# A change to a kernel

A Trainium2 kernel in raw Bass. Each change is traced through the code before it is run; then its result is given, and at the end why.

## The inputs

From the reference program:

~~~python
kernel_name = 'mk_seq_postln_d4_jaxref_r8_fc1d3a'
~~~

The reference program's inputs, by name, type and shape:

~~~text
L0_attn_x: float32 [4, 512, 128]
L0_attn_w_qkv: float32 [128, 384]
L0_attn_ln_w: float32 [128]
L0_attn_w_proj: float32 [128, 128]
L0_ffn_router_weight: float32 [16, 128]
L0_ffn_e_bias: float32 [16]
L0_ffn_gate_w: float32 [16, 64, 128]
L0_ffn_up_w: float32 [16, 64, 128]
L0_ffn_down_w: float32 [16, 128, 64]
L0_ffn_sh_gate_w: float32 [128, 128]
L0_ffn_sh_up_w: float32 [128, 128]
L0_ffn_sh_down_w: float32 [128, 128]
L1_attn_Wq: float32 [24, 128]
L1_attn_Wk: float32 [24, 128]
L1_attn_Wv: float32 [128, 128]
L1_attn_Wo: float32 [128, 128]
L1_attn_scale: float32 []
L1_ffn_w_g: float32 [128, 8]
L1_ffn_c_fc: float32 [8, 128, 512]
L1_ffn_c_proj: float32 [8, 512, 128]
L2_attn_w_aq: float32 [128, 8, 128]
L2_attn_w_ak: float32 [128, 8, 128]
L2_attn_w_av: float32 [128, 8, 128]
L2_attn_w_ao: float32 [8, 128, 128]
L2_ffn_positions: int32 [128]
L2_ffn_theta: float32 [32]
L2_ffn_gamma1: float32 [128]
L2_ffn_gamma2: float32 [128]
L2_ffn_q_w: float32 [128, 1024]
L2_ffn_q_b: float32 [1024]
L2_ffn_k_w: float32 [128, 1024]
L2_ffn_k_b: float32 [1024]
L2_ffn_v_w: float32 [128, 1024]
L2_ffn_v_b: float32 [1024]
L2_ffn_o_w: float32 [1024, 128]
L2_ffn_o_b: float32 [128]
L2_ffn_router_w: float32 [128, 31]
L2_ffn_router_b: float32 [31]
L2_ffn_sh_w1: float32 [128, 128]
L2_ffn_sh_b1: float32 [128]
L2_ffn_sh_w2: float32 [128, 128]
L2_ffn_sh_b2: float32 [128]
L2_ffn_re_w1: float32 [31, 128, 128]
L2_ffn_re_b1: float32 [31, 128]
L2_ffn_re_w2: float32 [31, 128, 128]
L2_ffn_re_b2: float32 [31, 128]
L3_attn_W_in: float32 [512, 128]
L3_attn_conv_w: float32 [256, 1, 4]
L3_attn_conv_b: float32 [256]
L3_attn_W_gates: float32 [512, 256]
L3_attn_b_gates: float32 [512]
L3_attn_forget_base: float32 [256]
L3_attn_W_out: float32 [128, 256]
L3_attn_gamma1: float32 [128]
L3_attn_gamma2: float32 [128]
L3_attn_W_grow: float32 [512, 128]
L3_attn_W_shrink: float32 [128, 256]
L3_ffn_task_ids: int32 [4]
L3_ffn_gw1: float32 [128, 256]
L3_ffn_gb1: float32 [256]
L3_ffn_gw2: float32 [256, 8]
L3_ffn_gb2: float32 [8]
L3_ffn_We1: float32 [8, 128, 256]
L3_ffn_be1: float32 [8, 256]
L3_ffn_We2: float32 [8, 256, 128]
L3_ffn_be2: float32 [8, 128]
L3_ffn_Ws1: float32 [128, 256]
L3_ffn_bs1: float32 [256]
L3_ffn_Ws2: float32 [256, 128]
L3_ffn_bs2: float32 [128]
~~~

## The kernel

This version passes the check below. Parts that the changes do not touch are left out, as marked.

~~~python
from contextlib import ExitStack
import numpy as np
import concourse.bass as bass
from concourse import mybir
F32 = mybir.dt.float32
BF16 = mybir.dt.bfloat16
U32 = mybir.dt.uint32
F32R = mybir.dt.float32r
ACT = mybir.ActivationFunctionType
ALU = mybir.AluOpType
AX = mybir.AxisListType
P = 128
B = 4
T = 512
N = B * T
NT = N // P
QT = T // P
NEG = -1.0e30
EXPERTS = 8
CAPACITY = int(2 * 1.25 * N / EXPERTS)
# ... lines 21 to 23 left out
def cols(c, n=T):
    return bass.ds(c * n, n)
class Stage:
    def __init__(self, core, name):
        self.core, self.nc, self.name = core, core.nc, name
# ... lines 29 to 36 left out
    def sb(self, name, shape, dtype=F32):
        return self.ctx.enter_context(self.nc.sbuf_tensor(f"{self.name}_{name}", shape, dtype))
    def sem(self, name):
        self.sems.append(self.nc.alloc_semaphore(f"{self.name}_{name}"))
        return self.sems[-1]
class Steps:
    def __init__(self, engine, sem, base=0):
        self.engine, self.sem, self.base, self.n = engine, sem, base, 0
# ... lines 45 to 49 left out
    def sync(self, sp):
        pass
    def tensor_early(self, pe):
        pass
    def tensor(self, pe, out_ready):
        pass
    def scalar(self, act):
        pass
    def vector(self, dve, b):
        pass
class Core:
    def __init__(self, nc, ctx, dram):
        self.nc, self.dram = nc, dram
        self.spent = []
        def sb(name, shape, dtype=F32):
            return ctx.enter_context(nc.sbuf_tensor(name, shape, dtype))
        self.x = sb("x_fm", [P, N])
        self.sum = sb("sum_fm", [P, N])
        self.psum = ctx.enter_context(nc.psum_tensor("psum", [P, 8, T], F32))
        self.ident = sb("ident", [P, P])
# ... lines 70 to 74 left out
        self.maskb = sb("maskb", [P, P], BF16)
# ... lines 76 to 79 left out
    core.spent = []
def keep_busy(core, pe, bank, n):
    for _ in range(n):
        core.nc.tensor.matmul(core.psum[:, bank, 0:T // 2], core.mean_w[:], core.rope_tables[:, 0, 0:T // 2], start=True, stop=True)
# ... lines 84 to 90 left out
    tables, scale = core.rope_tables, 64 ** -0.5
# ... lines 92 to 98 left out
        ident_loaded, angles_loaded, consts_loaded, tiles_ready, reduced, sin_ready, dve_step = (st.sem(n) for n in (
            "ident_loaded", "angles_loaded", "consts_loaded", "tiles_ready", "reduced", "sin_ready", "dve_step"))
# ... lines 101 to 118 left out
            def _(pe):
                pe.wait_ge(ident_loaded, 16)
                for b in range(B):
                    pe.wait_ge(x_loaded[b], 16)
                    for q in range(QT):
                        last = nc.tensor.transpose(core.psum[:, b, q * P:(q + 1) * P], xt[:, b * QT + q, :], core.ident[:])
                    last.then_inc(tiles_ready, 1)
            @block.scalar
            def _(act):
                for b in range(B):
                    act.wait_ge(tiles_ready, b + 1)
                    nc.scalar.activation(core.x[:, cols(b)], core.psum[:, b, :], ACT.Copy)
                act.wait_ge(reduced, 1)
                nc.scalar.activation(sin, ang[:], ACT.Sin).then_inc(sin_ready, 1)
                nc.scalar.activation(sin_h[:], ang[:], ACT.Sin, scale=0.5).then_inc(sin_ready, 1)
# ... lines 134 to 155 left out
        self.core, self.nc, self.src, self.dst, self.center, self.eps_col, self.gamma, self.src_ready = core, core.nc, src, dst, center, eps_col, gamma, src_ready
# ... lines 157 to 162 left out
    def wait(self, engine, b):
        engine.wait_ge(self.out_ready, b + 1)
# ... lines 165 to 177 left out
        to = self.sq[:, b % 2, :]
# ... lines 179 to 201 left out
    def __init__(self, core, first, second=None, ahead=None):
        self.core, self.first, self.second, self.ahead = core, first, second, ahead or Ahead()
        self.last = second or first
        self.wait = self.last.wait
    def sync(self, sp):
        self.ahead.sync(sp)
    def gpsimd(self, pool):
        if self.second is not None:
            for b in range(B):
                self.second.square(pool, self.core.nc.gpsimd, b)
# ... lines 212 to 259 left out
        head = Head(core, Norm(core, st, name, src, dst, center=True, eps_col=0), ahead=ahead)
        with core.nc.Block() as block:
            @block.sync
            def _(sp):
                head.sync(sp)
            @block.tensor
            def _(pe):
                head.tensor(pe)
            @block.scalar
            def _(act):
                head.scalar(act)
            @block.vector
            def _(dve):
                head.vector(dve)
class StoreFront(Ahead):
    def __init__(self, core, st):
        self.core = core
# ... lines 277 to 280 left out
        nc, core = self.core.nc, self.core
# ... lines 282 to 291 left out
    def vector(self, dve, b):
        if b >= 1:
            self.copy(dve, b - 1)
        if b == B - 1:
            self.copy(dve, b)
    def sync(self, sp):
        for b in range(B):
            sp.wait_ge(self.tiles_out, b + 1)
            sp.dma_start(self.out[:, b * QT:(b + 1) * QT, :], self.xt[:, b * QT:(b + 1) * QT, :]).then_inc(self.stored, 16)
        sp.wait_ge(self.stored, 16 * B)
# ... lines 302 to 312 left out
    def sync(self, sp):
        sp.dma_start(self.wqkv[:], self.dram["l0_wqkv"]).then_inc(self.loaded, 16)
        sp.dma_start(self.wmask[:], self.dram["c_wmask"]).then_inc(self.loaded, 16)
        sp.dma_start(self.vecs[:, 0:1], self.dram["l0_lnw"]).then_inc(self.loaded, 16)
        sp.dma_start(self.vecs[:, 1:5], self.dram["c_headmask"]).then_inc(self.loaded, 16)
        sp.dma_start(self.wproj[:], self.dram["l0_wproj"]).then_inc(self.loaded, 16)
def window_attention(core):
    nc, dram = core.nc, core.dram
    G, HG, W = 4, 4, 4
    L = 32
# ... lines 323 to 337 left out
        p_t = st.sb("p_t", [P, G, QT * HG * L])
# ... lines 339 to 499 left out
                def transpose(c, g):
                    dve.wait_ge(p_ready, G * c + g + 1)
                    nc.vector.transpose(p_t[:, g, :], p_sb[:, g, :]).then_inc(pt_ready, 1)
# ... lines 503 to 539 left out
SENT = -3.0e38
HIT = 3.0e38
PLACES = 4
# ... lines 543 to 546 left out
        self.core, self.x, self.resid = core, x, resid
        self.act_func, self.n_slots, self.ring, self.tiles, self.glu = act_func, n_slots, ring, tiles, glu
# ... lines 549 to 556 left out
        self.w_hi, self.w_lo = (st.sb(f"w_{n}", [P, ring, w_cols], F32R) for n in ("hi", "lo"))
        self.x_hi, self.x_lo = (st.sb(f"x_{n}", [P, N], F32R) for n in ("hi", "lo"))
        self.acc = [core.psum[:, 4 + b, :] for b in range(B)]
        self.w_loaded = [st.sem(f"w{r}_loaded") for r in range(ring)]
        self.x_rounded, self.w_rounded, self.w_split = (st.sem(n) for n in ("x_rounded", "w_rounded", "w_split"))
# ... lines 562 to 571 left out
    def round_x(self, act, head):
        for b in range(B):
            head.wait(act, b)
            self.core.nc.scalar.activation(self.x_hi[:, cols(b)], self.x[:, cols(b)], ACT.Copy).then_inc(self.x_rounded, 1)
# ... lines 576 to 587 left out
    up, tiles, ring, glu, n_slots = ex.up, ex.tiles, ex.ring, ex.glu, ex.n_slots
# ... lines 589 to 597 left out
        hi, lo = (st.sb(n, [P, PLACES, T], F32R) for n in ("hi", "lo"))
# ... lines 599 to 727 left out
                    return {} if ex.b1 is None else {"bias": ex.b1[:, s * tiles + t:s * tiles + t + 1]}
# ... lines 729 to 807 left out
        self.core, self.ex, self.x, self.n_experts = core, ex, x, n_experts
        self.KT = 2 if hid_dram is not None else 1
        self.rw = st.sb("rw", [P, self.KT, n_experts])
        self.bias = st.sb("bias", [P, n_experts])
# ... lines 812 to 825 left out
    def sync(self, sp):
        for to, of in self.loads:
            sp.dma_start(to, of).then_inc(self.loaded, 16)
        for s in range(self.ex.ring):
            self.ex.load_weights(sp, s)
    def tensor(self, pe, out_ready):
        if self.hw is None:
            pe.wait_ge(self.loaded, 16 * len(self.loads))
            for b in range(B):
                pe.wait_ge(out_ready, b + 1)
                for t in range(b * QT, (b + 1) * QT):
                    last = self.core.nc.tensor.matmul(self.logits[:, t, :], self.x[:, t * P:(t + 1) * P], self.rw[:, 0, :], start=True, stop=True)
            last.then_inc(self.logits_ready, 1)
# ... lines 839 to 841 left out
    rw, bias, logits, loaded, logits_ready, loads = front.rw, front.bias, front.logits, front.loaded, front.logits_ready, front.loads
# ... lines 843 to 845 left out
        scores = st.sb("scores", [P, NT, E])
# ... lines 847 to 849 left out
        mask = st.sb("mask", [P, NT, E])
# ... lines 851 to 870 left out
            def _(sp):
                head.sync(sp)
            @block.gpsimd
            def _(pool):
                for s in range(ex.ring):
                    ex.split_weights(pool, s)
                ex.split_x(pool)
# ... lines 878 to 1032 left out
    return Norm(core, st, name, core.sum, core.x, center=True, eps_col=0, **places)
# ... lines 1034 to 1039 left out
        front = RouterFront(core, st, ex, x=core.x, w_dram=d["l0_router"], n_experts=16, bias_dram=d["l0_ebias"], table=([P, 2, 16], d["c_tri"]))
        head = Head(core, layer_norm(core, st, "n0a"), ahead=front)
# ... lines 1042 to 1045 left out
        self.core = core
# ... lines 1047 to 1051 left out
        self.w1_hi, self.w1_lo = (st.sb(f"w1_{n}", [P, EXPERTS, T], F32R) for n in ("hi", "lo"))
# ... lines 1053 to 1060 left out
        for to, name in ((self.rw, "l1_router"), (self.counts, "c_counts"), (self.slot_base, "c_slotbase"), (self.home, "c_home")):
# ... lines 1062 to 1072 left out
    def tensor(self, pe, out_ready):
        pe.wait_ge(self.consts_loaded, 4 * 16)
        for b in range(B):
            pe.wait_ge(out_ready, b + 1)
            for t in range(b * QT, (b + 1) * QT):
                last = self.core.nc.tensor.matmul(self.logits[:, t, :], self.core.x[:, t * P:(t + 1) * P], self.rw[:], start=True, stop=True)
        last.then_inc(self.logits_ready, 1)
def capacity_router(core, front, head, rows, slots, chosen):
    nc = core.nc
    E = EXPERTS
# ... lines 1083 to 1094 left out
            def _(sp):
                head.sync(sp)
            @block.gpsimd
            def _(pool):
                pool.wait_ge(front.consts_loaded, 4 * 16)
                nc.gpsimd.tensor_copy(rows[:, :, :, P:P + 1].bitcast(U32), front.home[:].unsqueeze(3))
                for b in range(B):
                    pool.wait_ge(first_rows, b + 1)
                    tiles = slice(b * QT, (b + 1) * QT)
                    nc.gpsimd.tensor_copy(rows[:, tiles, 1, 0:P], rows[:, tiles, 0, 0:P])
# ... lines 1105 to 1167 left out
def capacity_experts(core, front, rows, slots, chosen, w1_hi, w1_lo):
    nc, dram = core.nc, core.dram
    E = EXPERTS
    J = CAPACITY // P
    HALF = 3
# ... lines 1173 to 1178 left out
        x_hi, x_lo = (st.sb(f"x_{n}", [P, 2, CAPACITY], F32R) for n in ("hi", "lo"))
# ... lines 1180 to 1183 left out
        (sent_first, sent, turned, x_rounded, x_split, hid_psum, hid_ready, out_psum, out_ready, returned, joined) = (st.sem(n) for n in (
            "sent_first", "sent", "turned", "x_rounded", "x_split", "hid_psum", "hid_ready", "out_psum", "out_ready", "returned", "joined"))
        (all_rounded, all_split, shares_ready, weight_ready, weight_psum, weight_copied, all_hid_psum, all_hid_ready, all_out_psum, weighed, added) = (
            st.sem(n) for n in ("all_rounded", "all_split", "shares_ready", "weight_ready", "weight_psum", "weight_copied", "all_hid_psum",
                                "all_hid_ready", "all_out_psum", "weighed", "added"))
# ... lines 1189 to 1324 left out
                def round_x(i):
                    for c in range(2):
                        act.wait_ge(turned, 2 * i + c + 1)
                        nc.scalar.activation(x_hi[:, i % 2, bass.ds(firsts[c], widths[c])], x_bank[c], ACT.Copy).then_inc(x_rounded, 1)
# ... lines 1329 to 1420 left out
        front = RouterFront(core, st, ex, x=core.x, w_dram=d["l3_router"], n_experts=8, bias_dram=d["l3_rbias"], hid_dram=d["l3_gw1"],
                            hid_bias_dram=d["l3_gb1"], more_loads=[(b1[:], d["l3_b1"]), (b2[:], d["l3_b2"])])
        head = Head(core, layer_norm(core, st, "n3a"), ahead=front)
        router(core, "r3", "softmax_top", front, head, top=2, gates_t=gt, ex=ex)
        experts(core, "e3", ex)
def rope_attention(core, name, front, head, *, x, heads):
    nc = core.nc
    G = 8
    NU = B * G
    RING = 5
    AHEAD = 2
    biased = front.v_bias is not None
    w, w_loaded, tables, tables_loaded, v_bias, o_bias = front.w, front.w_loaded, front.tables, front.tables_loaded, front.v_bias, front.o_bias
    merged = heads == 1
    dv = P // heads
    half = dv // 2
    halves = [(lo, lo + half if lo // half % 2 == 0 else lo - half) for lo in range(0, P, half)]
    order = (3, 0, 2, 1)
    per_unit = QT * heads
    n_items = NU * per_unit
    steps = NU * QT
    qk_cols = P + 1 if biased else P
    v_at, o_at = 2 * qk_cols, 2 * qk_cols + P
    copy_on_dve = [(j % 2 == 0 if heads == 2 else order[j % QT] in (3, 0)) for j in range(n_items)]
# ... lines 1445 to 1448 left out
    with Stage(core, name) as st:
        raw, swapped, rot = (st.sb(n, [P, 2, T]) for n in ("raw", "swapped", "rot"))
        qs, ks = (st.sb(n, [P, 3, T]) for n in "qk")
        vs = st.sb("v", [P, 4, QT, P])
        wvo = st.sb("wvo", [P, G, P]) if merged else None
        w_hi, w_lo = (st.sb(f"w_{n}", [P, G, 2, P], F32R) for n in ("hi", "lo"))
        x_hi, x_lo = (st.sb(f"x_{n}", [P, N], F32R) for n in ("hi", "lo"))
        w_rounded, w_split, x_rounded, x_split = (st.sem(n) for n in ("w_rounded", "w_split", "x_rounded", "x_split"))
# ... lines 1457 to 1465 left out
        cos_ready = [st.sem(f"{n}_cos_ready") for n in "qk"]
# ... lines 1467 to 1471 left out
        mask_zeroed, mask_set = st.sem("mask_zeroed"), st.sem("mask_set")
        ring = [core.psum[:, k, :] for k in range(RING)]
        misc = [core.psum[:, RING + k, :] for k in range(2)]
# ... lines 1475 to 1477 left out
        with nc.Block() as block:
# ... lines 1479 to 1518 left out
            def _(pe):
                def project_q(V):
# ... lines 1521 to 1534 left out
                def project_k(V):
# ... lines 1536 to 1550 left out
                def prepare():
# ... lines 1552 to 1562 left out
                def scores(K):
# ... lines 1564 to 1575 left out
                def transpose(K, h):
                    j, q = K * heads + h, order[K % QT]
                    pe.wait_ge(probs_ready, j + 1)
                    for k in range(q + 1):
                        last = nc.tensor.transpose(ring[j % RING][:, k * P:(k + 1) * P], probs[:, j % 4, k * P:(k + 1) * P], core.ident[:])
                    last.then_inc(pt_psum, 1)
                def values(U, key_tiles):
# ... lines 1583 to 1592 left out
                    for k in key_tiles:
                        for h in range(heads):
                            d = slice(h * dv, (h + 1) * dv)
                            stationary = vs[:, b, k, :] if merged else vs[:, U % 4, k, d]
                            last = nc.tensor.matmul(misc[1][d, k * P:T], stationary, p_t[:, U % 2, h, k, k * P:T], start=k == 0, stop=k == QT - 1,
                                                    skip_group_check=True)
# ... lines 1599 to 1617 left out
                def between(U, slot):
# ... lines 1619 to 1662 left out
            def _(act):
                def unrotated(V, j):
# ... lines 1665 to 1669 left out
                    at = (j + 1) * qk_cols - 1
                    bias = {"bias": w[:, g, at:at + 1]} if biased else {}
                    nc.scalar.activation(raw[:, j, :], misc[j], ACT.Identity, **bias).then_inc(raw_ready[j], 1)
                def exponential(K):
# ... lines 1674 to 1676 left out
                    for j, h in step_items(K):
# ... lines 1678 to 1680 left out
                        nc.scalar.activation(probs[:, j % 4, 0:(q + 1) * P], ring[j % RING][:, 0:(q + 1) * P], ACT.Exp, scale=-1.0,
                                             bias=nmax[:, j % 8:j % 8 + 1], accum_out=rsum[:, U % 2, q, h:h + 1]).then_inc(probs_ready, 1)
                def copy_t(K):
# ... lines 1684 to 1696 left out
                def round_w(g):
                    act.wait_ge(w_loaded[g], 16)
                    pair = w[:, g, 0:2 * qk_cols].rearrange("p (j n) -> p j n", j=2)[:, :, 0:P]
                    nc.scalar.activation(w_hi[:, g, :, :], pair, ACT.Copy).then_inc(w_rounded, 1)
                def round_x(b):
                    head.wait(act, b)
                    nc.scalar.activation(x_hi[:, cols(b)], x[:, cols(b)], ACT.Copy).then_inc(x_rounded, 1)
# ... lines 1704 to 1727 left out
            def _(dve):
                def cosine(V, j):
                    dve.wait_ge(raw_ready[j], V + 1)
                    if V >= 1:
                        dve.wait_ge(qk_ready, 2 * V - 1 + j)
                    nc.vector.tensor_tensor(rot[:, j, :], raw[:, j, :], tables[:, 2 * j, :], ALU.mult).then_inc(cos_ready[j], 1)
                def copy_v(V):
# ... lines 1735 to 1738 left out
                    bias = v_bias[:, g * P:(g + 1) * P].unsqueeze(1).to_broadcast([P, QT, P])
                    nc.vector.tensor_tensor(vs[:, V % 4, :, :], misc[0].rearrange("p (t d) -> p t d", d=P), bias, ALU.add).then_inc(v_ready, 1)
                def prepare():
                    for k, to in enumerate([vs[:, b, :, :].rearrange("p t d -> p (t d)") for b in range(B)]
                                           + [wvo[:, 4 * k:4 * k + 4, :].rearrange("p g d -> p (g d)") for k in range(2)]):
                        dve.wait_ge(prep_psum, k + 1)
                        nc.vector.tensor_copy(to, (ring + [acc])[k]).then_inc(prep_done, 1)
                def maximum(K, which=slice(None)):
                    q = order[K % QT]
                    for j, h in step_items(K)[which]:
# ... lines 1749 to 1752 left out
                        nc.vector.tensor_tensor_reduce(s, s, mask[:, (QT - 1 - q) * P:], scale=-1.0, scalar=-SENT, op0=ALU.add, op1=ALU.min,
                                                       accum_out=nmax[:, j % 8:j % 8 + 1]).then_inc(max_ready, 1)
                def copy_t(K):
                    U, q = K // QT, order[K % QT]
                    for j, h in step_items(K):
                        if copy_on_dve[j]:
# ... lines 1759 to 1761 left out
                            nc.vector.tensor_copy(p_t[:, U % 2, h, 0:q + 1, q * P:(q + 1) * P],
                                                  ring[j % RING][:, 0:(q + 1) * P].rearrange("p (k n) -> p k n", n=P)).then_inc(copied_dve, 1)
                def inverse_sums(U):
                    dve.wait_ge(probs_ready, per_unit * (U + 1))
                    if U >= 2:
                        dve.wait_ge(wide_ready, U - 1)
                    nc.vector.reciprocal(rinv[:, U % 2, :, :], rsum[:, U % 2, :, :]).then_inc(rinv_ready, 1)
                def normalise(U):
                    dve.wait_ge(values_done, heads * (U + 1))
                    dve.wait_ge(r_copied, U + 1)
                    if U >= 2:
                        dve.wait_ge(out_done, U - 1)
                    nc.vector.tensor_tensor(y[:, U % 2, :], misc[1], r_sb[:], ALU.mult).then_inc(y_ready, 1)
                def add_out(b):
                    dve.wait_ge(out_done, (b + 1) * G)
                    if biased:
                        nc.vector.scalar_tensor_tensor(core.sum[:, cols(b)], acc, o_bias[:], x[:, cols(b)], ALU.add, ALU.add).then_inc(sum_done, 1)
                    else:
                        nc.vector.tensor_tensor(core.sum[:, cols(b)], acc, x[:, cols(b)], ALU.add).then_inc(sum_done, 1)
                def low_w(g):
                    dve.wait_ge(w_rounded, g + 1)
                    pair = w[:, g, 0:2 * qk_cols].rearrange("p (j n) -> p j n", j=2)[:, :, 0:P]
                    nc.vector.tensor_tensor(w_lo[:, g, :, :], pair, w_hi[:, g, :, :].bitcast(F32), ALU.subtract).then_inc(w_split, 1)
                def low_x(b):
                    dve.wait_ge(x_rounded, b + 1)
                    nc.vector.tensor_tensor(x_lo[:, cols(b)], x[:, cols(b)], x_hi[:, cols(b)].bitcast(F32), ALU.subtract).then_inc(x_split, 1)
                nc.vector.memset(mask[:], 0.0).then_inc(mask_zeroed, 1)
                dve.wait_ge(mask_zeroed, 1)
                nc.vector.tensor_copy(mask[:, T - P:T], core.maskb[:]).then_inc(mask_set, 1)
                head.vector(dve)
                dve.wait_ge(mask_set, 1)
                low_x(0)
                for g in range(AHEAD + 1):
                    low_w(g)
                dve.wait_ge(tables_loaded, 32 if biased else 16)
                for V in range(AHEAD):
                    cosine(V, 0)
                    if merged:
                        cosine(V, 1)
                    else:
                        copy_v(V)
                if merged:
                    prepare()
                maximum(0)
                for K in range(steps):
                    U, n = K // QT, K % QT
                    if K + 1 == steps:
                        copy_t(K)
                    elif heads == 2 and n == QT - 1:
                        maximum(K + 1, slice(0, 1))
                        copy_t(K)
                        maximum(K + 1, slice(1, 2))
                    else:
                        maximum(K + 1)
                        copy_t(K)
                    if n == 0 and U >= 1:
                        inverse_sums(U - 1)
                    if n == 0 and U >= 2 and (U - 1) % G == 0:
                        add_out((U - 1) // G - 1)
                    if n == 1 and U + AHEAD < NU:
                        cosine(U + AHEAD, 0)
                        if merged:
                            cosine(U + AHEAD, 1)
                        else:
                            copy_v(U + AHEAD)
                    if n == 1 and U + AHEAD + 1 < G:
                        low_w(U + AHEAD + 1)
                    if n == 1 and 1 <= U < B:
                        low_x(U)
                    if n == 2 and U >= 1:
                        normalise(U - 1)
# ... lines 1833 to 1838 stand in the diff
        self.w_dram, self.table_dram, self.v_bias_dram, self.o_bias_dram = w_dram, table_dram, v_bias_dram, o_bias_dram
        qk_cols = P + 1 if biased else P
        self.w = st.sb(f"{name}_w", [P, self.G, 2 * qk_cols + 2 * P])
        self.tables = tables if tables is not None else st.sb(f"{name}_tables", [P, 4, T])
        self.v_bias = st.sb(f"{name}_v_bias", [P, self.G * P]) if biased else None
        self.o_bias = st.sb(f"{name}_o_bias", [P, 1]) if biased else None
        self.w_loaded = [st.sem(f"{name}_w{g}_loaded") for g in range(self.G)]
        self.tables_loaded = st.sem(f"{name}_tables_loaded")
    def sync(self, sp):
        sp.dma_start(self.w[:, 0, :], self.w_dram[0]).then_inc(self.w_loaded[0], 16)
        if self.table_dram is not None:
            sp.dma_start(self.tables[:], self.table_dram).then_inc(self.tables_loaded, 16)
        if self.v_bias is not None:
            sp.dma_start(self.v_bias[:], self.v_bias_dram.partition_broadcast(P)).then_inc(self.tables_loaded, 16)
            sp.dma_start(self.o_bias[:], self.o_bias_dram).then_inc(self.tables_loaded, 16)
        for g in range(1, self.G):
            sp.dma_start(self.w[:, g, :], self.w_dram[g]).then_inc(self.w_loaded[g], 16)
def attn2(core):
# ... lines 1857 to 1863 stand in the diff
        high = st.sb("high", [P, 4, T], BF16)
        rest = st.sb("rest", [P, 4, T])
        middle = st.sb("middle", [P, 4, T], BF16)
        (proj_ready, high_ready, rest_ready, middle_ready, parts_dve, parts_pool, v_psum, v_zero, v_ones) = (
            st.sem(n) for n in ("proj_ready", "high_ready", "rest_ready", "middle_ready", "parts_dve", "parts_pool", "v_psum", "v_zero", "v_ones"))
        items = [(b, kind, g) for b in range(B) for kind in range(2) for g in range(2)]
        ps = [core.psum[:, k, :] for k in range(4)]
        def wait_parts(engine, n):
            engine.wait_ge((parts_dve, parts_pool)[n % 2], n // 2 + 1)
        with nc.Block() as block:
            @block.sync
            def _(sp):
                head.sync(sp)
            @block.tensor
            def _(pe):
# ... lines 1879 to 1881 left out
                for n, (b, kind, g) in enumerate(items):
                    if kind == 0 and g == 0:
                        head.wait(pe, b)
# ... lines 1885 to 1888 left out
                    nc.tensor.matmul(ps[n % 4], w_wide[:, kind, g, :], core.x[:, cols(b)], start=True, stop=True).then_inc(proj_ready, 1)
                    if kind == 1 and g == 1:
                        for t in range(QT):
                            at = b * T + t * P
                            last = nc.tensor.matmul(core.psum[:, 4 + b, t * P:(t + 1) * P], core.x[:, at:at + P], wv[:], start=True, stop=True)
                        last.then_inc(v_psum, 1)
                pe.wait_ge(rest_ready, len(items) - 3)
                keep_busy(core, pe, 0, 9)
            @block.scalar
            def _(act):
                def high_of(n):
                    kind = items[n][1]
                    act.wait_ge(proj_ready, n + 1)
                    if n >= 4:
                        act.wait_ge(rest_ready, n - 3)
                    bias = {"bias": part_cols[:, 4:5]} if kind == 1 else {}
                    nc.scalar.activation(high[:, n % 4, :], ps[n % 4], ACT.Identity, **bias).then_inc(high_ready, 1)
                def middle_of(n):
# ... lines 1907 to 1910 left out
                    nc.scalar.activation(middle[:, n % 4, :], rest[:, n % 4, :], ACT.Identity,
                                         scale=part_cols[:, 2 * kind + 1:2 * kind + 2]).then_inc(middle_ready, 1)
# ... lines 1913 to 1920 left out
            def _(pool):
                nc.gpsimd.memset(v_aug[:], 0.0).then_inc(v_zero, 1)
                for n in range(1, len(items), 2):
                    b, kind, g = items[n]
                    pool.wait_ge(middle_ready, n + 1)
                    to = (q_parts, k_parts)[kind][:, g, cols(b)]
                    nc.gpsimd.tensor_tensor(to, middle[:, n % 4, :], rest[:, n % 4, :], ALU.add).then_inc(parts_pool, 1)
# ... lines 1928 to 1953 left out
def direction_attention(core, q_parts, k_parts, v_aug, w_out, sum_spread, out_loaded, following):
    nc = core.nc
    H = 4
# ... lines 1957 to 1960 left out
    with Stage(core, "a1") as st:
        mask_wide = st.sb("mask_wide", [P, QT, P], BF16)
        tops = st.sb("tops", [P, 2, H, QT, 4])
        nmax = st.sb("nmax", [P, QT, H])
# ... lines 1965 to 1991 left out
        with nc.Block() as block:
# ... lines 1993 to 2017 left out
            def _(pe):
# ... lines 2019 to 2063 left out
                def values(s):
# ... lines 2065 to 2267 left out
class HawkFront(Ahead):
    def __init__(self, core, st):
        d = core.dram
        C, K = 2, 4
# ... lines 2272 to 2282 left out
    def sync(self, sp):
        for to, of in self.loads:
            sp.dma_start(to[:], of).then_inc(self.loaded, 16)
# ... lines 2286 to 2293 left out
def recurrence(core, front, head, xn, x2):
    nc = core.nc
    K = 4
# ... lines 2297 to 2320 left out
            def _(sp):
                head.sync(sp)
# ... lines 2323 to 2681 left out
~~~

## The check

Each version is built for the chip and then run in the instruction-level simulator with its race detector on. The run must end, and the outputs must be finite and agree with the reference within bounds. A version can fail by a data race, a semaphore race, a deadlock, NaN or inf, wrong values, a read of memory that it has not written, or a refusal by the build. The simulator fills memory that was never written with NaN and refuses most reads of bytes that still belong to an earlier tile.

## Change 1, to the kernel above

~~~diff
--- before.py
+++ after.py
@@ -1833,6 +1833,382 @@
                 inverse_sums(NU - 1)
                 normalise(NU - 1)
                 add_out(B - 1)
+def token_attention(core, name, front, head, *, x):
+    nc = core.nc
+    G = 8
+    NU = B * G
+    RING = 5
+    AHEAD = 3
+    w, w_loaded, tables, tables_loaded = front.w, front.w_loaded, front.tables, front.tables_loaded
+    half = P // 2
+    halves = [(0, half), (half, 0)]
+    order = (3, 0, 2, 1)
+    steps = NU * QT
+    v_at, o_at = 2 * P, 3 * P
+    blocks = 2 * NT
+    copy_on_dve = (3, 0)
+    def copies(K, on_dve):
+        return sum((order[k % QT] in copy_on_dve) == on_dve for k in range(K + 1))
+    def block_of(U):
+        return U + QT - 1
+    def blocks_before(U):
+        b, g = U // G, U % G
+        return 8 * b + (4 if g < 4 else 8)
+    with Stage(core, name) as st:
+        raw, swapped, rot = (st.sb(n, [P, 2, T]) for n in ("raw", "swapped", "rot"))
+        qs, ks = (st.sb(n, [P, 3, T]) for n in "qk")
+        total = st.sb("total", [P, B, QT, P])
+        xw = st.sb("xw", [P, QT, G, P])
+        wvo_hi, wvo_lo = (st.sb(f"wvo_{n}", [P, G, P], F32R) for n in ("hi", "lo"))
+        w_hi, w_lo = (st.sb(f"w_{n}", [P, G, 2, P], F32R) for n in ("hi", "lo"))
+        x_hi, x_lo = (st.sb(f"x_{n}", [P, N], F32R) for n in ("hi", "lo"))
+        mask = st.sb("mask", [P, T])
+        probs = st.sb("probs", [P, 4, T])
+        p_t = st.sb("p_t", [P, 2, QT, T])
+        nmax = st.sb("nmax", [P, 8])
+        rsum, rinv = (st.sb(n, [P, 2, QT]) for n in ("rsum", "rinv"))
+        y = st.sb("y", [P, 2, QT, P])
+        swap_loaded = [st.sem(f"{n}_swapped") for n in "qk"]
+        raw_ready = [st.sem(f"{n}_raw_ready") for n in "qk"]
+        cos_ready = [st.sem(f"{n}_cos_ready") for n in "qk"]
+        (w_rounded, w_split, x_rounded, x_split, wvo_rounded, wvo_split, mask_zeroed, mask_set, proj_ready, prep_psum, total_set, sin_ready, qk_ready,
+         s_ready, max_ready, probs_ready, pt_psum, copied_dve, copied_act, rinv_ready, xw_psum, xw_ready, values_done, y_ready, added,
+         turned, sum_done) = (st.sem(n) for n in (
+             "w_rounded", "w_split", "x_rounded", "x_split", "wvo_rounded", "wvo_split", "mask_zeroed", "mask_set", "proj_ready", "prep_psum",
+             "total_set", "sin_ready", "qk_ready", "s_ready", "max_ready", "probs_ready", "pt_psum", "copied_dve", "copied_act", "rinv_ready",
+             "xw_psum", "xw_ready", "values_done", "y_ready", "added", "turned", "sum_done"))
+        ring = [core.psum[:, k, :] for k in range(RING)]
+        misc = [core.psum[:, RING + k, :] for k in range(2)]
+        val = core.psum[:, 7, :]
+        with nc.Block() as block:
+            @block.sync
+            def _(sp):
+                head.sync(sp)
+                for V in range(NU):
+                    for j in range(2):
+                        sp.wait_ge(raw_ready[j], V + 1)
+                        if V >= 1:
+                            sp.wait_ge(qk_ready, 2 * V - 1 + j)
+                        for lo, hi in halves:
+                            sp.dma_start(swapped[hi:hi + half, j, :], raw[lo:lo + half, j, :]).then_inc(swap_loaded[j], 16)
+            @block.gpsimd
+            def _(pool):
+                def rotate(V):
+                    for j, to in enumerate((qs, ks)):
+                        pool.wait_ge(swap_loaded[j], (V + 1) * 32)
+                        nc.gpsimd.tensor_tensor(swapped[:, j, :], swapped[:, j, :], tables[:, 2 * j + 1, :], ALU.mult).then_inc(sin_ready, 1)
+                        pool.wait_ge(sin_ready, 2 * V + j + 1)
+                        pool.wait_ge(cos_ready[j], V + 1)
+                        if V >= 3:
+                            pool.wait_ge(s_ready, QT * (V - 2))
+                        nc.gpsimd.tensor_tensor(to[:, V % 3, :], rot[:, j, :], swapped[:, j, :], ALU.add).then_inc(qk_ready, 1)
+                def accumulate(U):
+                    b = U // G
+                    pool.wait_ge(y_ready, U + 1)
+                    if U % G == 0:
+                        pool.wait_ge(total_set, b + 1)
+                    else:
+                        pool.wait_ge(added, U)
+                    nc.gpsimd.tensor_tensor(total[:, b, :, :], total[:, b, :, :], y[:, U % 2, :, :], ALU.add).then_inc(added, 1)
+                head.gpsimd(pool)
+                pool.wait_ge(tables_loaded, 16)
+                for V in range(NU):
+                    rotate(V)
+                    if V >= AHEAD:
+                        accumulate(V - AHEAD)
+                for U in range(NU - AHEAD, NU):
+                    accumulate(U)
+            @block.tensor
+            def _(pe):
+                def project_q(V):
+                    b, g = V // G, V % G
+                    if V < G:
+                        pe.wait_ge(w_split, g + 1)
+                    if g == 0:
+                        pe.wait_ge(x_split, b + 1)
+                    if V > AHEAD:
+                        pe.wait_ge(xw_ready, min(V, blocks))
+                    elif V == AHEAD:
+                        pe.wait_ge(xw_ready, QT)
+                    if V >= 1:
+                        pe.wait_ge(raw_ready[0], V)
+                    nc.tensor.matmul(misc[0], w_hi[:, g, 0, :], x_hi[:, cols(b)], start=True, stop=False)
+                    nc.tensor.matmul(misc[0], w_lo[:, g, 0, :], x_hi[:, cols(b)], start=False, stop=False)
+                    nc.tensor.matmul(misc[0], w_hi[:, g, 0, :], x_lo[:, cols(b)], start=False, stop=True).then_inc(proj_ready, 1)
+                def project_k(V):
+                    b, g = V // G, V % G
+                    if V >= 1:
+                        pe.wait_ge(raw_ready[1], V)
+                    if V > G + AHEAD:
+                        pe.wait_ge(sum_done, (V - AHEAD - 2) // G)
+                    nc.tensor.matmul(misc[1], w_hi[:, g, 1, :], x_hi[:, cols(b)], start=True, stop=False)
+                    nc.tensor.matmul(misc[1], w_lo[:, g, 1, :], x_hi[:, cols(b)], start=False, stop=False)
+                    nc.tensor.matmul(misc[1], w_hi[:, g, 1, :], x_lo[:, cols(b)], start=False, stop=True).then_inc(proj_ready, 1)
+                def prepare():
+                    head.wait(pe, B - 1)
+                    for k, bank in enumerate((ring[4], val)):
+                        for g in range(4 * k, 4 * k + 4):
+                            if g >= 1:
+                                pe.wait_ge(w_loaded[g], 16)
+                            last = nc.tensor.matmul(bank[:, g % 4 * P:(g % 4 + 1) * P], w[:, g, v_at:v_at + P], w[:, g, o_at:o_at + P], start=True, stop=True)
+                        last.then_inc(prep_psum, 1)
+                    for b in range(B):
+                        for t in range(QT):
+                            last = nc.tensor.transpose(ring[b][:, t * P:(t + 1) * P], x[:, b * T + t * P:b * T + (t + 1) * P], core.ident[:])
+                        last.then_inc(prep_psum, 1)
+                def block_bank(m):
+                    return val if m in (0, 2) else misc[0]
+                def head_block(m):
+                    b, h, t = m // 8, m % 8 // 4, m % 4
+                    to, at = block_bank(m), slice(b * T + t * P, b * T + (t + 1) * P)
+                    if m == 0:
+                        pe.wait_ge(wvo_split, 2)
+                    elif m < QT:
+                        pe.wait_ge(xw_ready, m - 1)
+                    if to is not val:
+                        pe.wait_ge(raw_ready[0], max(m, AHEAD))
+                    nc.tensor.matmul(to, x_hi[:, at], wvo_hi[:, 4 * h:4 * h + 4, :].rearrange("p g d -> p (g d)"), start=True, stop=False)
+                    nc.tensor.matmul(to, x_hi[:, at], wvo_lo[:, 4 * h:4 * h + 4, :].rearrange("p g d -> p (g d)"), start=False, stop=False)
+                    nc.tensor.matmul(to, x_lo[:, at], wvo_hi[:, 4 * h:4 * h + 4, :].rearrange("p g d -> p (g d)"), start=False, stop=True).then_inc(xw_psum, 1)
+                def scores(K):
+                    U, q = K // QT, order[K % QT]
+                    if K % QT == 0:
+                        pe.wait_ge(qk_ready, 2 * U + 2)
+                    if K >= RING:
+                        on_dve = order[(K - RING) % QT] in copy_on_dve
+                        pe.wait_ge(copied_dve if on_dve else copied_act, copies(K - RING, on_dve))
+                    else:
+                        pe.wait_ge(total_set, B)
+                        pe.wait_ge(wvo_split, 2)
+                    nc.tensor.matmul(ring[K % RING][:, 0:(q + 1) * P], qs[:, U % 3, q * P:(q + 1) * P], ks[:, U % 3, 0:(q + 1) * P],
+                                     start=True, stop=True).then_inc(s_ready, 1)
+                def transpose(K):
+                    q = order[K % QT]
+                    pe.wait_ge(probs_ready, K + 1)
+                    for k in range(q + 1):
+                        last = nc.tensor.transpose(ring[K % RING][:, k * P:(k + 1) * P], probs[:, K % 4, k * P:(k + 1) * P], core.ident[:])
+                    last.then_inc(pt_psum, 1)
+                def values(U, queries):
+                    g = U % G
+                    if queries[0] == QT - 1:
+                        pe.wait_ge(xw_ready, blocks_before(U))
+                        if U >= 1:
+                            pe.wait_ge(y_ready, U)
+                        pe.wait_ge(copied_dve, 2 * (U + 1))
+                        pe.wait_ge(copied_act, 2 * (U + 1))
+                    for q in queries:
+                        for k in range(q + 1):
+                            last = nc.tensor.matmul(val[:, q * P:(q + 1) * P], p_t[:, U % 2, k, q * P:(q + 1) * P], xw[:, k, g, :],
+                                                    start=k == 0, stop=k == q, skip_group_check=True)
+                    if queries[-1] == 0:
+                        last.then_inc(values_done, 1)
+                def turn_back(b):
+                    pe.wait_ge(added, G * (b + 1))
+                    if b + 1 < B:
+                        pe.wait_ge(raw_ready[1], G * (b + 1) + 1 + AHEAD)
+                    for t in range(QT):
+                        last = nc.tensor.transpose(misc[1][:, t * P:(t + 1) * P], total[:, b, t, :], core.ident[:])
+                    last.then_inc(turned, 1)
+                def between(U, n):
+                    V = U + AHEAD
+                    if n == 0 and U == 0:
+                        head_block(0)
+                    if n == 1:
+                        if U == 0:
+                            head_block(1)
+                            head_block(2)
+                        elif block_of(U) < blocks:
+                            head_block(block_of(U))
+                        if U >= 1:
+                            values(U - 1, (3,))
+                    if n == 2:
+                        if U == 0:
+                            head_block(3)
+                        else:
+                            values(U - 1, (2, 1, 0))
+                        if U > 1 and U % G == 1:
+                            turn_back(U // G - 1)
+                    if n == 3 and V < NU:
+                        project_q(V)
+                        project_k(V)
+                head.tensor(pe)
+                keep_busy(core, pe, 6, 5)
+                for V in range(AHEAD - 1):
+                    project_q(V)
+                    project_k(V)
+                prepare()
+                pe.wait_ge(raw_ready[1], AHEAD - 1)
+                project_q(AHEAD - 1)
+                project_k(AHEAD - 1)
+                keep_busy(core, pe, 0, 6)
+                scores(0)
+                for K in range(steps):
+                    U, n = K // QT, K % QT
+                    if K + 1 < steps:
+                        scores(K + 1)
+                    transpose(K)
+                    between(U, n)
+                for n in range(QT - 1):
+                    between(NU, n)
+                keep_busy(core, pe, 0, 8)
+                turn_back(B - 1)
+                keep_busy(core, pe, 0, 3)
+            @block.scalar
+            def _(act):
+                def unrotated(V, j):
+                    act.wait_ge(proj_ready, 2 * V + j + 1)
+                    if V >= 1:
+                        act.wait_ge(swap_loaded[j], V * 32)
+                        act.wait_ge(cos_ready[j], V)
+                    nc.scalar.activation(raw[:, j, :], misc[j], ACT.Identity).then_inc(raw_ready[j], 1)
+                def exponential(K):
+                    U, q = K // QT, order[K % QT]
+                    if K % QT == 0 and U >= 2:
+                        act.wait_ge(rinv_ready, U - 1)
+                    act.wait_ge(max_ready, K + 1)
+                    if K >= 4:
+                        act.wait_ge(pt_psum, K - 3)
+                    nc.scalar.activation(probs[:, K % 4, 0:(q + 1) * P], ring[K % RING][:, 0:(q + 1) * P], ACT.Exp, scale=-1.0,
+                                         bias=nmax[:, K % 8:K % 8 + 1], accum_out=rsum[:, U % 2, q:q + 1]).then_inc(probs_ready, 1)
+                def copy_t(K):
+                    U, q = K // QT, order[K % QT]
+                    if q not in copy_on_dve:
+                        act.wait_ge(pt_psum, K + 1)
+                        if U >= 2:
+                            act.wait_ge(values_done, U - 1)
+                        nc.scalar.activation(p_t[:, U % 2, 0:q + 1, q * P:(q + 1) * P],
+                                             ring[K % RING][:, 0:(q + 1) * P].rearrange("p (k n) -> p k n", n=P), ACT.Copy).then_inc(copied_act, 1)
+                def copy_block(m):
+                    b, h, t = m // 8, m % 8 // 4, m % 4
+                    act.wait_ge(xw_psum, m + 1)
+                    if b >= 1:
+                        act.wait_ge(values_done, 8 * (b - 1) + 4 * (h + 1))
+                    bank = val if m in (0, 2) else misc[0]
+                    nc.scalar.activation(xw[:, t, 4 * h:4 * h + 4, :].rearrange("p g d -> p (g d)"), bank, ACT.Copy).then_inc(xw_ready, 1)
+                def round_w(g):
+                    act.wait_ge(w_loaded[g], 16)
+                    pair = w[:, g, 0:2 * P].rearrange("p (j n) -> p j n", j=2)
+                    nc.scalar.activation(w_hi[:, g, :, :], pair, ACT.Copy).then_inc(w_rounded, 1)
+                def round_x(b):
+                    head.wait(act, b)
+                    nc.scalar.activation(x_hi[:, cols(b)], x[:, cols(b)], ACT.Copy).then_inc(x_rounded, 1)
+                head.scalar(act)
+                round_x(0)
+                for g in range(AHEAD):
+                    round_w(g)
+                for V in range(AHEAD - 1):
+                    unrotated(V, 0)
+                    unrotated(V, 1)
+                for k, bank in enumerate((ring[4], val)):
+                    act.wait_ge(prep_psum, k + 1)
+                    nc.scalar.activation(wvo_hi[:, 4 * k:4 * k + 4, :].rearrange("p g d -> p (g d)"), bank, ACT.Copy).then_inc(wvo_rounded, 1)
+                for b in range(1, B, 2):
+                    act.wait_ge(prep_psum, 2 + b + 1)
+                    nc.scalar.activation(total[:, b, :, :].rearrange("p t d -> p (t d)"), ring[b], ACT.Copy).then_inc(total_set, 1)
+                exponential(0)
+                for K in range(steps):
+                    U, n = K // QT, K % QT
+                    if K + 1 < steps:
+                        exponential(K + 1)
+                    copy_t(K)
+                    if n == 0 and U + AHEAD - 1 < NU:
+                        unrotated(U + AHEAD - 1, 0)
+                        unrotated(U + AHEAD - 1, 1)
+                    if U == 0 and n < 3:
+                        for m in ((0,), (1, 2), (3,))[n]:
+                            copy_block(m)
+                    if n == 1 and U + AHEAD < G:
+                        round_w(U + AHEAD)
+                    if n == 1 and 1 <= U < B:
+                        round_x(U)
+                    if n == 2 and U >= 1 and block_of(U) < blocks:
+                        copy_block(block_of(U))
+            @block.vector
+            def _(dve):
+                def cosine(V, j):
+                    dve.wait_ge(raw_ready[j], V + 1)
+                    if V >= 1:
+                        dve.wait_ge(qk_ready, 2 * V - 1 + j)
+                    nc.vector.tensor_tensor(rot[:, j, :], raw[:, j, :], tables[:, 2 * j, :], ALU.mult).then_inc(cos_ready[j], 1)
+                def maximum(K):
+                    q = order[K % QT]
+                    dve.wait_ge(s_ready, K + 1)
+                    if K >= 8:
+                        dve.wait_ge(probs_ready, K - 7)
+                    s = ring[K % RING][:, 0:(q + 1) * P]
+                    nc.vector.tensor_tensor_reduce(s, s, mask[:, (QT - 1 - q) * P:], scale=-1.0, scalar=-SENT, op0=ALU.add, op1=ALU.min,
+                                                   accum_out=nmax[:, K % 8:K % 8 + 1]).then_inc(max_ready, 1)
+                def copy_t(K):
+                    U, q = K // QT, order[K % QT]
+                    if q in copy_on_dve:
+                        dve.wait_ge(pt_psum, K + 1)
+                        if U >= 2:
+                            dve.wait_ge(values_done, U - 1)
+                        nc.vector.tensor_copy(p_t[:, U % 2, 0:q + 1, q * P:(q + 1) * P],
+                                              ring[K % RING][:, 0:(q + 1) * P].rearrange("p (k n) -> p k n", n=P)).then_inc(copied_dve, 1)
+                def inverse_sums(U):
+                    dve.wait_ge(probs_ready, QT * (U + 1))
+                    if U >= 2:
+                        dve.wait_ge(y_ready, U - 1)
+                    nc.vector.reciprocal(rinv[:, U % 2, :], rsum[:, U % 2, :]).then_inc(rinv_ready, 1)
+                def normalise(U):
+                    dve.wait_ge(values_done, U + 1)
+                    dve.wait_ge(rinv_ready, U + 1)
+                    if U >= 2:
+                        dve.wait_ge(added, U - 1)
+                    nc.vector.tensor_tensor(y[:, U % 2, :, :], val.rearrange("p (t d) -> p t d", d=P),
+                                            rinv[:, U % 2, :].unsqueeze(2).to_broadcast([P, QT, P]), ALU.mult).then_inc(y_ready, 1)
+                def sum_out(b):
+                    dve.wait_ge(turned, b + 1)
+                    nc.vector.tensor_copy(core.sum[:, cols(b)], misc[1]).then_inc(sum_done, 1)
+                def low_w(g):
+                    dve.wait_ge(w_rounded, g + 1)
+                    pair = w[:, g, 0:2 * P].rearrange("p (j n) -> p j n", j=2)
+                    nc.vector.tensor_tensor(w_lo[:, g, :, :], pair, w_hi[:, g, :, :].bitcast(F32), ALU.subtract).then_inc(w_split, 1)
+                def low_x(b):
+                    dve.wait_ge(x_rounded, b + 1)
+                    nc.vector.tensor_tensor(x_lo[:, cols(b)], x[:, cols(b)], x_hi[:, cols(b)].bitcast(F32), ALU.subtract).then_inc(x_split, 1)
+                nc.vector.memset(mask[:], 0.0).then_inc(mask_zeroed, 1)
+                dve.wait_ge(mask_zeroed, 1)
+                nc.vector.tensor_copy(mask[:, T - P:T], core.maskb[:]).then_inc(mask_set, 1)
+                head.vector(dve)
+                dve.wait_ge(mask_set, 1)
+                low_x(0)
+                for g in range(AHEAD):
+                    low_w(g)
+                dve.wait_ge(tables_loaded, 16)
+                for V in range(AHEAD - 1):
+                    cosine(V, 0)
+                    cosine(V, 1)
+                for k, bank in enumerate((ring[4], val)):
+                    dve.wait_ge(wvo_rounded, k + 1)
+                    nc.vector.tensor_tensor(wvo_lo[:, 4 * k:4 * k + 4, :].rearrange("p g d -> p (g d)"), bank,
+                                            wvo_hi[:, 4 * k:4 * k + 4, :].rearrange("p g d -> p (g d)").bitcast(F32), ALU.subtract).then_inc(wvo_split, 1)
+                for b in range(0, B, 2):
+                    dve.wait_ge(prep_psum, 2 + b + 1)
+                    nc.vector.tensor_copy(total[:, b, :, :].rearrange("p t d -> p (t d)"), ring[b]).then_inc(total_set, 1)
+                maximum(0)
+                for K in range(steps):
+                    U, n = K // QT, K % QT
+                    if K + 1 < steps:
+                        maximum(K + 1)
+                    copy_t(K)
+                    if n == 0 and U >= 1:
+                        inverse_sums(U - 1)
+                    if n == 1 and U + AHEAD - 1 < NU:
+                        cosine(U + AHEAD - 1, 0)
+                        cosine(U + AHEAD - 1, 1)
+                    if n == 1 and U + AHEAD < G:
+                        low_w(U + AHEAD)
+                    if n == 1 and 1 <= U < B:
+                        low_x(U)
+                    if n == 2 and U >= 1:
+                        normalise(U - 1)
+                    if n == 3 and U > 1 and U % G == 1:
+                        sum_out(U // G - 1)
+                inverse_sums(NU - 1)
+                normalise(NU - 1)
+                sum_out(B - 1)
 class RopeFront(Ahead):
     def __init__(self, core, st, name, *, w_dram, biased, tables=None, table_dram=None, v_bias_dram=None, o_bias_dram=None):
         self.G = 8
@@ -1857,7 +2233,7 @@
     with Stage(core, "a2f") as st:
         front = RopeFront(core, st, "a2", w_dram=core.dram["l2_heads"], biased=False, table_dram=core.dram["c_rope2"])
         head = Head(core, layer_norm(core, st, "n1f", xc=(5, 3, 4, 7), var=(0, 1)), ahead=front)
-        rope_attention(core, "a2", front, head, x=core.x, heads=1)
+        token_attention(core, "a2", front, head, x=core.x)
 def direction_scores(core, head, w_wide, wv, part_cols, q_parts, k_parts, v_aug, scores_loaded):
     nc = core.nc
     with Stage(core, "a1p") as st:
~~~

### Trace

1. Hunks, in order.
   - Hunk 1 adds `token_attention`. It uses ring banks 0-4, `misc` banks 5 and 6, and `val` bank 7. It adds SBUF buffers such as `xw`, `total`, `wvo_hi/lo` and `y`, and semaphores such as `xw_psum`, `xw_ready`, `added`, `turned` and `sum_done`. `AHEAD = 3`, `NU = 32`, `steps = 128`, `blocks = 32`.
   - Hunk 2 makes `attn2` call it in place of `rope_attention`.

2. Shapes and algebra.
   - `wvo` for head g is `w[:, g, v].T @ w[:, g, o]`, four heads of 128 columns per bank, so 512 fp32 fill 2 KiB.
   - `head_block` gives `x.T @ wvo`, with tokens on partitions.
   - `values` uses `p_t` (keys on partitions, queries as columns) against `xw[:, k, g, :]`, so the result has queries on partitions. `rsum` also sits on query partitions, so `rinv[...].unsqueeze(2)` is the right broadcast.
   - `total` starts as x transposed and is turned back at the end. The arithmetic closes.

3. Do the four accumulation groups in `val` clear one another? The Trainium skill's PSUM page says a first matmul clears the written-bits of its whole bank and quadrants, not the data. The loop finishes query block 3 with all its keys before block 2 starts, then 1, then 0. No group is open when another starts, so the data survives.

4. Ring banks. `scores(K)` for K >= 5 waits for the copy of K-5.
   - K=5: K-5=0, q=3, on DVE, `copies(0, True)`=1.
   - K=8: K-5=3, q=1, on ACT, `copies(3, False)`=2.
   - K=127: K-5=122, n=2, on ACT, count 61, which is the 61st ACT copy.
   - For K < 5 the waits `total_set >= 4` and `wvo_split >= 2` cover the preparation's readers of banks 0-4.

5. `val`, bank 7. Block 0 waits `wvo_split >= 2`, which follows both ACT's and DVE's reads. Block 2 waits `xw_ready >= 1`, so block 0 has been copied. `values(0, (3,))` waits `xw_ready >= 4`, and later units wait `y_ready >= U`. Every reuse is covered.

6. Bank 5, `misc[0]`, serves `project_q` and all head blocks except 0 and 2.
   - At U=0, blocks 1 and 3 go there. Block 1 waits `raw_ready[0] >= 3`, so projections 0-2 have been read. Block 3 waits `xw_ready >= 2`, so block 1 has been copied.
   - `project_q(3)` at U=0, n=3 takes the branch `elif V == AHEAD` and waits `xw_ready >= 4`: blocks 0-3 have been copied. Good.

7. U=1. At n=1 the code runs `head_block(block_of(1))`, and `block_of(U)` returns `U + QT - 1` = 4. Block 4 is written to bank 5 after `raw_ready[0] >= 4`. At n=3 the code runs `project_q(4)`, which writes bank 5 with `start=True`. Its wait is `pe.wait_ge(xw_ready, min(V, blocks))` = 4. But `copy_block(4)` brings `xw_ready` to 5. Does a count of 4 already hold? Yes, from blocks 0-3 at U=0, so this wait does not cover block 4.

8. Does another wait close it? ACT's order around it is: at K=6, `exponential(7)`, `copy_t(6)`, then `copy_block(4)` (n == 2, U >= 1). PE's order from n=3 (K=7) is: `scores(8)`, `transpose(7)`, `project_q(4)`.
   - `scores(8)` needs `qk_ready >= 6` (unit 2) and `copied_act >= 2`, the copy of K=3.
   - `transpose(7)` needs `probs_ready >= 8`, which comes from `exponential(7)`, issued on ACT before `copy_block(4)`.
   - `project_q(4)` also needs `w_split >= 5` (`round_w(4)` at K=5, `low_w(4)` at U=1, n=1) and `raw_ready[0] >= 4` (`unrotated(3, 0)` at K=4).
   - The `values(0, ...)` calls at n=1 and n=2 need only `xw_ready >= 4`, `copied_dve >= 2` and `copied_act >= 2`.

   None of these follows ACT's read of block 4. PE's write to bank 5 and ACT's read of bank 5 are unordered.

9. Is the reverse path meaningful? ACT's later `unrotated(4, 0)` waits `proj_ready >= 9`, but that orders only ACT after PE. Nothing holds PE back. With `copy_t(6)` standing before `copy_block(4)` on ACT, the matmul can readily arrive first or together with the read. The PSUM page names a TensorE write meeting a ScalarE read in one bank and quadrant as a collision.

10. The same gap in the middle and at the end. V=5 at U=2 waits 5, while block 5 brings the count to 6. V=31 at U=28 waits 31, while block 31 brings it to 32. So it repeats in every unit from 1 to 28.

11. Bank 6, `misc[1]`. `turn_back(0)` runs at U=9, n=2 and waits `raw_ready[1] >= 12`, which covers projections 0-11. At n=3, `project_k(12)` waits `sum_done, (12 - 5) // 8` = 0, which always holds. The reader `sum_out(0)` is issued on DVE at U=9, n=3, after `copy_t(39)`. `project_k(12)` follows `transpose(39)` and has no tie to it. This is a second unordered pair, at V=12, 20 and 28. It comes much later in the run.

12. Could a deadlock stop the run before U=1?
    - `unrotated(2, ...)` runs on ACT at K=0 after `exponential(1)` and `copy_t(0)`; that copy is DVE's, and `exponential(1)` needs DVE's maxima of the scores of K=0 and 1, not a transpose.
    - `scores(1)` precedes `transpose(0)` on PE, and `head_block(1)` comes at K=1 after them. ACT reaches `unrotated(2, 0)` without needing it.
    - `scores(8)` needs `rotate(2)`, whose cosine runs on DVE at U=0, n=1.
    - Pool's `rotate(3)` needs `s_ready >= 4`.

    No cycle appears.

13. Space. The added stage sums to about 118 KiB per partition. The other live buffers are partly left out, so the total cannot be formed. The new operands are SBUF-only on Pool, and the narrow columns are fp32. No refusal is seen.

14. Weighing. The bank 5 pair at U=1 is met first and holds on every schedule, since no wait connects the two accesses. The bank 6 pair is the same kind. Wrong values would be only a consequence, and the race detector should report first. The forecast is a data race on PSUM bank 5 between `project_q(4)` and `copy_block(4)`.

Verdict before the run: it fails with a data race (chance of passing: 4 in 100).

### Result

The version failed with a data race.

~~~text
PsumBankConflict: PSUM bank conflict (core 0): DVE READ(psum) and the earlier PE WRITE(psum) both use PSUM bank 0, partitions 0-31, and nothing orders them: the earlier instruction is PE instruction #2431 and engine DVE is only synchronized with PE instructions through #2407.
Prior Instruction I-6887 :  PE Matmult out=[dt.float32@psum_set:[[4096, 128], [1, 256]]] in=[dt.float32@rope_tables_set:[[2048, 128], [1, 256]], dt.float32@mean_w_set:[[128, 128], [1, 128]]] start_tensor_calc=True stop_tensor_calc=True tile_size=(128, 128) tile_position=(0, 0) 
Current Instruction I-9568 : DVE TensorCopy wait:S[a2_prep_psum]>=3 out=[dt.float32@a2_total_set:[[2048, 128], [1, 512]]] in=[dt.float32@psum_set:[[4096, 128], [1, 512]]]  update:S[a2_total_set]++1
~~~

## Trying a fix

The message sets DVE's `total` copy for b=0 (wait `prep_psum` >= 3) against a filler matmul in bank 0. Count 3 comes with the last transpose into `ring[0]`, PE #2407. Twelve transposes for b=1 to 3, six matmuls of `project_q(2)`/`project_k(2)` and six fillers make 24, so #2431 is the sixth matmul of `keep_busy(core, pe, 0, 6)`. That added call can overwrite x's transpose before DVE reads it; only `scores(0)`, after it, waits for `total_set`. PE must make that wait before the fillers, which keeps them and their bank. Steps 7 and 11 found two waits one short, on `xw_ready` and `sum_done`; both are mended. Pool's partial wait on `total_set`, raised by ACT and DVE in no fixed order, becomes a full one.

~~~diff
--- before.py
+++ after.py
@@ -1907,5 +1907,5 @@
                     pool.wait_ge(y_ready, U + 1)
                     if U % G == 0:
-                        pool.wait_ge(total_set, b + 1)
+                        pool.wait_ge(total_set, B)
                     else:
                         pool.wait_ge(added, U)
@@ -1928,5 +1928,5 @@
                         pe.wait_ge(x_split, b + 1)
                     if V > AHEAD:
-                        pe.wait_ge(xw_ready, min(V, blocks))
+                        pe.wait_ge(xw_ready, min(V + 1, blocks))
                     elif V == AHEAD:
                         pe.wait_ge(xw_ready, QT)
@@ -1941,5 +1941,5 @@
                         pe.wait_ge(raw_ready[1], V)
                     if V > G + AHEAD:
-                        pe.wait_ge(sum_done, (V - AHEAD - 2) // G)
+                        pe.wait_ge(sum_done, (V - AHEAD - 1) // G)
                     nc.tensor.matmul(misc[1], w_hi[:, g, 1, :], x_hi[:, cols(b)], start=True, stop=False)
                     nc.tensor.matmul(misc[1], w_lo[:, g, 1, :], x_hi[:, cols(b)], start=False, stop=False)
@@ -2041,4 +2041,5 @@
                 project_q(AHEAD - 1)
                 project_k(AHEAD - 1)
+                pe.wait_ge(total_set, B)
                 keep_busy(core, pe, 0, 6)
                 scores(0)
~~~

All four `total` copies now precede the fillers, and none needs a PE instruction after `prepare`, so the wait cannot lock. `project_q(4)` waits for count 5, which `copy_block(4)` supplies from a matmul two slots earlier. `project_k(12)` waits for `sum_done` 1; `sum_out(0)` needs only `turn_back(0)` and `scores(40)`, both issued before it. No buffer is added. The remaining risk is a later fault in left-out lines, or values that the first run never reached. Chance of passing: 80 in 100.

The patched version passed the check.

The run confirms the ordering at bank 0; the patched version was not run on a chip. PE's new wait on `total_set` before the fillers, the last hunk, cures the fault, giving up the overlap of fillers with the copies. The other three hunks were not tested alone. Pool's wait adds no needed order: `y_ready` already follows `scores(0)`. "Only `scores(0)`" is too narrow: `scores(1)` to `scores(4)` wait too. "`sum_out(0)` needs only" omits `normalise(8)`, earlier on DVE.

## Why change 1 failed

A filler matmul is a write like any other: it needs an ordering after the bank's pending reads on other engines, and a wait behind it gives none. The Trainium skill's PSUM page calls a TensorE write meeting a VectorE read in one bank and quadrant a hardware error with wrong reads.

These lines are new, so no earlier order protected them. The filler may also overwrite x before it is copied, so a chip is exposed to harm (not run).

The trace in hindsight. The forecast of a data race was right, but the pair that it named is not the one reported. Step 14 decided it with "The bank 5 pair at U=1 is met first"; the reported pair is in bank 0, before `scores(0)`. Step 4 checked only the waits inside `scores`, and no step examined `keep_busy(core, pe, 0, 6)`. The sum of 118 KiB in step 13 recomputes.

The trace's own two races follow from the printed code, though no message shows them. `project_q(4)` waits for 4 while block 4 makes 5; the patched version has `min(V + 1, blocks)`, which is 5. `project_k(12)` waits for 7 // 8 = 0; the patched version has 8 // 8 = 1. Neither remains there. Neither result settles them, since no run tested these hunks alone.

To carry over. When filler matmuls write a PSUM bank, treat them as real writes: list the pending reads and writes of that bank on other engines, and find a wait ahead of the filler call that orders it after them, directly or through other waits. A wait that comes after the call does not do this.
